# A change to a kernel

A Trainium2 kernel in raw Bass. Each change is traced through the code before it is run; then its result is given, and at the end why.

## The inputs

The reference program's inputs, by name, type and shape:

~~~text
L0_attn_hidden_states: float32 [8, 512, 512]
L0_attn_Wq: float32 [512, 2048]
L0_attn_Wk: float32 [512, 512]
L0_attn_Wv: float32 [512, 512]
L0_attn_Wo: float32 [2048, 512]
L0_ffn_router_w: float32 [32, 512]
L0_ffn_e_bias: float32 [32]
L0_ffn_W_gate: float32 [32, 512, 256]
L0_ffn_W_up: float32 [32, 512, 256]
L0_ffn_W_down: float32 [32, 256, 512]
L0_ffn_shared_gate: float32 [512, 512]
L0_ffn_shared_up: float32 [512, 512]
L0_ffn_shared_down: float32 [512, 512]
~~~

## The kernel

This version passes the check below. Parts that the changes do not touch are left out, as marked.

~~~python
from contextlib import ExitStack
import concourse.bass as bass
import numpy as np
from concourse import mybir
P = 128
F32 = mybir.dt.float32
BF16 = mybir.dt.bfloat16
FP16 = mybir.dt.float16
I32 = mybir.dt.int32
U32 = mybir.dt.uint32
ALU = mybir.AluOpType
ACT = mybir.ActivationFunctionType
AX_X = mybir.AxisListType.X
DM = 512
DC = DM // P
# ... lines 16 to 18 left out
DH = 128
HALF = DH // 2
SEQ = 512
NT = SEQ // P
# ... lines 23 to 29 left out
THREE = ((0, 0), (0, 1), (1, 0))
X_SCALE = 2.0 ** 10
W_SCALE = 2.0 ** 10
O_SCALE = 2.0 ** 8
def attention_phase(nc, x, w_q, w_k, w_v, w_o, consts, x2, acc, rows):
    B = x.shape[0]
    QK = (G + 1) * DH
    with ExitStack() as ctx:
        def sb(name, shape, dt=F32):
            return ctx.enter_context(nc.sbuf_tensor(name, shape, dt))
        def sem(name):
            return ctx.enter_context(nc.semaphore(name))
        wq = [sb(f"wq_{n}", [P, DC, HEADS * DH], FP16) for n in ("high", "low")]
        wkv = [sb(f"wkv_{n}", [P, DC, KV, 2 * DH], FP16) for n in ("high", "low")]
        wo = [sb(f"wo_{n}", [P, HEADS, DM], FP16) for n in ("high", "low")]
# ... lines 45 to 57 left out
        o_t = [sb(f"o_t_{n}", [P, G, SEQ], FP16) for n in ("high", "low")]
        x_in = sb("x_in", [P, NT, DM])
        x_acc = sb("x_acc", [P, NT, DM])
        x_t = [sb(f"x_t_{n}", [P, DC, SEQ], FP16) for n in ("high", "low")]
# ... lines 62 to 83 left out
        bn = sb("bn", [P, NT, 6])
# ... lines 85 to 89 left out
        tr_ps = [ctx.enter_context(nc.psum_tensor(f"tr_ps{n}", [P, 512], F32)) for n in range(2)]
# ... lines 91 to 95 left out
        w_high = sem("w_high")
        w_low = sem("w_low")
        masks_cast = sem("masks_cast")
        x_loaded = sem("x_loaded")
# ... lines 100 to 102 left out
        stats_step = sem("stats_step")
# ... lines 104 to 432 left out
        def _(dve):
# ... lines 434 to 466 left out
            def x_low(b, i, bank):
                dve.wait_ge(x_high_ready, NT * b + i + 1)
                nc.vector.scalar_tensor_tensor(out=x_t[1][:, :, i * P:(i + 1) * P],
                                               in0=bank[:].rearrange("p (c t) -> p c t", c=DC), scalar=X_SCALE,
                                               in1=x_t[0][:, :, i * P:(i + 1) * P], op0=ALU.mult,
                                               op1=ALU.subtract).then_inc(x_t_ready, 1)
# ... lines 473 to 561 left out
            def residual(c, b, g, tiles, bank=None):
                for i in tiles:
                    dve.wait_ge(projected, NT * c + PROJECTION.index(i) + 1)
                    if g:
                        dve.wait_ge(x2_added[i % 2], NT // 2 * c)
                    else:
                        dve.wait_ge(acc_loaded, 16 * (b + 1))
                    nc.vector.scalar_tensor_tensor(out=x_acc[:, i, :], in0=(bank or score_ps[i % 2])[:],
                                                   scalar=0.5 / (O_SCALE * W_SCALE), in1=x_acc[:, i, :], op0=ALU.mult,
                                                   op1=ALU.add).then_inc(x2_added[i % 2], 1)
# ... lines 572 to 637 left out
        def _(pe):
# ... lines 639 to 776 left out
            def unit(c, b, g, prepare, more):
# ... lines 778 to 780 left out
                held = c is not None and g > 0
# ... lines 782 to 843 left out
E_ = 32
GROUPS = 8
TOP_GROUPS = 3
K = 4
FF = 256
FC = FF // P
SH = 512
SC = SH // P
# ... lines 852 to 857 left out
def slot_tiles(cap):
    n = -(-cap // P)
    assert cap % n == 0
    return n, cap // n
AT_TOKEN = DM
# ... lines 863 to 877 stand in the diff
        return self.room[:, n, 0, :].rearrange("p (c i) -> p c i", c=DC)
    def up(self, n):
        return self.room[:, n, 1, :].rearrange("p (c i) -> p c i", c=DC)
    def down(self, n):
        return self.room[:, n, 2, :].rearrange("p (c d) -> p c d", c=FC)
# ... lines 883 to 894 stand in the diff
    cap = capacity(T)
    GE = E_ // GROUPS
    RING = 3
    PICK_STEPS = 19
    PLACE_STEPS = 9
    with ExitStack() as ctx:
        def sb(name, shape, dt=F32):
            return ctx.enter_context(nc.sbuf_tensor("r_" + name, shape, dt))
        def sem(name):
            return ctx.enter_context(nc.semaphore("r_" + name))
        ident = held.ident
        before = sb("before", [P, P])
# ... lines 907 to 912 left out
        which = sb("which", [P, E_])
# ... lines 914 to 928 stand in the diff
        rstd = sb("rstd", [P, NT])
# ... lines 930 to 957 left out
        tr_ps = [ctx.enter_context(nc.psum_tensor(f"r_tr_ps{n}", [P, 512], F32)) for n in range(2)]
        gate_ps = [ctx.enter_context(nc.psum_tensor(f"r_gate_ps{n}", [P, 512], F32)) for n in range(2)]
        up_ps = [ctx.enter_context(nc.psum_tensor(f"r_up_ps{n}", [P, 512], F32)) for n in range(2)]
        down_ps = gate_ps
# ... lines 962 to 967 left out
        shared_loaded = sem("shared_loaded")
# ... lines 969 to 975 stand in the diff
        h_step = sem("h_step")
        h_high_ready = sem("h_high_ready")
        h_low_ready = sem("h_low_ready")
        down_done = sem("down_done")
        summed = sem("summed")
        base_stored = sem("base_stored")
        stats_step = sem("stats_step")
        root_step = sem("root_step")
        newton_step = sem("newton_step")
        yn_ready = sem("yn_ready")
        yn_turned = sem("yn_turned")
        y_t_ready = sem("y_t_ready")
        y_high_ready = sem("y_high_ready")
# ... lines 989 to 998 left out
        token_copied = sem("token_copied")
# ... lines 1000 to 1010 stand in the diff
            for to, w in zip(raw, (shared_gate, shared_up, shared_down)):
                sp.dma_start(to, w.rearrange("(r p) n -> p r n", p=P)).then_inc(shared_loaded, 16)
            sp.dma_start(rw[:], router_w).then_inc(loaded, 16)
            sp.dma_start(bias[:], e_bias.partition_broadcast(P)).then_inc(loaded, 16)
            sp.dma_start(first[:], consts["first"].partition_broadcast(P)).then_inc(loaded, 16)
            sp.dma_start(which[:], consts["which"].partition_broadcast(P)).then_inc(loaded, 16)
# ... lines 1017 to 1045 stand in the diff
                    pool.wait_ge(down_done, NT * b)
                pool.wait_ge(h_high_ready, SC * b + f + 1)
                nc.gpsimd.tensor_tensor(h_part[1][:, f, :], h[:, f, :], h_part[0][:, f, :], ALU.subtract).then_inc(h_low_ready, 1)
            def copy_tokens(b):
                if b >= RING:
                    pool.wait_ge(scattered, ONE_SCATTER * (b - RING + 1))
                nc.gpsimd.tensor_copy(yn[b % RING][:, :, AT_TOKEN:AT_TOKEN + 1],
                                      token[:, b * NT:(b + 1) * NT].unsqueeze(2)).then_inc(token_copied, 1)
            def scatter(b, some):
                pool.wait_ge(rest_cleared, RING)
                pool.wait_ge(token_copied, b + 1)
                pool.wait_ge(yn_ready, NT * (b + 1))
                pool.wait_ge(slots_ready, b + 1)
                for n in some:
                    i, k = n // K, n % K
                    pool.indirect_dma_start(rows_dram, bass.IndirectOffsetOnAxis(ap=sk_i[:, i, k:k + 1], axis=0),
                                            yn[b % RING][:, i, :], None, bounds_check=E_ * cap - 1,
                                            oob_is_err=False).then_inc(scattered, 16)
            for n in range(RING):
                nc.gpsimd.memset(yn[n][:, :, AT_SLOTS + K:ROW], 0.0).then_inc(rest_cleared, 1)
            y_low(0)
            for b in range(B):
# ... lines 1068 to 1081 stand in the diff
            act.preload_act_table_set("natural_log_exp_and_others")
            def root(b):
                act.wait_ge(stats_step, (2 * NT + 1) * (b + 1))
                nc.scalar.activation(rstd[:], vpe[:], ACT.Ln).then_inc(root_step, 1)
                act.wait_ge(root_step, 2 * b + 1)
# ... lines 1087 to 1098 stand in the diff
                    for q in range(4):
                        m = 4 * n + q
                        act.wait_ge(w_turned, m + 1)
                        nc.scalar.activation(turned_w[n][0][:, :, q * P:(q + 1) * P], gate_ps[m % 2][:].rearrange("p (c t) -> p c t", c=4),
                                             ACT.Copy, scale=W_SCALE).then_inc(w_high_ready, 1)
# ... lines 1104 to 1107 left out
            def features(b):
                for i in range(NT):
                    act.wait_ge(yn_turned, NT * b + i + 1)
                    if b:
                        act.wait_ge(logits_done, b)
# ... lines 1113 to 1121 stand in the diff
                if m >= 2:
                    act.wait_ge(h_step, 2 * (m - 1))
                nc.scalar.activation(sig[:, f % 2, :], gate_ps[f % 2][:], ACT.Sigmoid, scale=1.0 / (X_SCALE * W_SCALE)).then_inc(sig_ready, 1)
            def h_high(b, f):
                act.wait_ge(h_step, 2 * (SC * b + f + 1))
                if b:
                    act.wait_ge(down_done, NT * b)
                nc.scalar.copy(h_part[0][:, f, :], h[:, f, :]).then_inc(h_high_ready, 1)
# ... lines 1130 to 1136 left out
            nc.scalar.copy(rw_t[:], tr_ps[0][:, 0:DC * E_].rearrange("p (c e) -> p c e", e=E_)).then_inc(rw_ready, 1)
            norm(0)
            weights_high()
            features(0)
# ... lines 1141 to 1165 stand in the diff
            pe.wait_ge(cast, 3)
            for d in range(DC):
                ins = nc.tensor.transpose(tr_ps[0][:, d * E_:(d + 1) * E_], rw[:, d * P:(d + 1) * P], ident[0:E_, 0:E_])
# ... lines 1169 to 1179 left out
            def turn(b):
                for i in range(NT):
                    pe.wait_ge(yn_ready, NT * b + i + 1)
                    if NT * b + i >= 2:
                        pe.wait_ge(y_high_ready, NT * b + i - 1)
                    for d in range(DC):
                        ins = nc.tensor.transpose(tr_ps[i % 2][:, d * P:(d + 1) * P], yn[b % RING][:, i, d * P:(d + 1) * P], ident[:])
                    ins.then_inc(yn_turned, 1)
# ... lines 1188 to 1206 left out
            def gate_up(b, f):
                m = SC * b + f
                if f < 2:
                    if b:
                        pe.wait_ge(summed, NT * b - 1 + f)
                        pe.wait_ge(h_step, 2 * SC * b)
                else:
                    pe.wait_ge(h_step, 2 * (m - 1))
                pe.wait_ge(y_low_ready, NT * (b + 1))
# ... lines 1216 to 1222 stand in the diff
                for f in chunks:
                    for n, (h_, w_) in enumerate(THREE):
                        ins = nc.tensor.matmul(down_ps[i % 2][:], h_part[h_][:, f, i * P:(i + 1) * P], sd[w_][:, f, :],
                                               start=(f == 0 and n == 0), stop=(f == SC - 1 and n == 2))
                if chunks[-1] == SC - 1:
                    ins.then_inc(down_done, 1)
# ... lines 1229 to 1265 stand in the diff
                for i in range(NT):
                    nc.vector.bn_aggr(mv[:, i, :], bn[:, i, :]).then_inc(stats_step, 1)
                dve.wait_ge(stats_step, base + 2 * NT)
                nc.vector.tensor_scalar(vpe[:], mv[:, :, 1], EPS, None, ALU.add).then_inc(stats_step, 1)
# ... lines 1270 to 1373 left out
            def silu_product(b, f):
                m = SC * b + f
                dve.wait_ge(sig_ready, m + 1)
                nc.vector.tensor_tensor(sig[:, f % 2, :], sig[:, f % 2, :], gate_ps[f % 2][:], ALU.mult).then_inc(h_step, 1)
                dve.wait_ge(h_step, 2 * m + 1)
                dve.wait_ge(up_done, m + 1)
                if b:
# ... lines 1381 to 1393 stand in the diff
            nc.vector.memset(ones_b[:], 1.0).then_inc(cast, 1)
            nc.vector.memset(seen[:], 0.0).then_inc(cast, 1)
# ... lines 1396 to 1410 left out
            best_groups(0)
# ... lines 1412 to 1418 stand in the diff
                    picks(0)
# ... lines 1420 to 1426 stand in the diff
                    placing(0)
                    slots(0)
# ... lines 1429 to 1442 stand in the diff
    XS = 4
    w_gate, w_up, w_down = w
    out_rows = out.rearrange("b t d -> (b t) d")
    with ExitStack() as ctx:
        def sb(name, shape, dt=F32):
            return ctx.enter_context(nc.sbuf_tensor("e_" + name, shape, dt))
        def sem(name):
            return ctx.enter_context(nc.semaphore("e_" + name))
        def sems(name, n):
            return [sem(f"{name}{i}") for i in range(n)]
        def banks(name):
            return [ctx.enter_context(nc.psum_tensor(f"e_{name}{n}", [P, 512], F32)) for n in range(2)]
# ... lines 1455 to 1459 left out
        yo = [sb(f"yo{n}", [ct, n_ct, DM]) for n in range(XS)]
        wg_part, wu_part, wd_part = ([[sb(f"{name}{n}_{part}", shape, FP16) for part in ("high", "low")] for n in range(2)]
                                     for name, shape in (("wg", [P, DC, FF]), ("wu", [P, DC, FF]), ("wd", [P, FC, DM])))
        xp_t = [[sb(f"xp_t{n}_{part}", [P, DC, cap], FP16) for part in ("high", "low")] for n in range(2)]
# ... lines 1464 to 1470 stand in the diff
        w_high = sem("w_high")
        w_low = sem("w_low")
        x_high_ready = sem("x_high_ready")
        h_high_ready = sem("h_high_ready")
        h_low_ready = sem("h_low_ready")
        mine_step = sem("mine_step")
        share_ready = sem("share_ready")
        added = sem("added")
        copied_out = sem("copied_out")
        turned = sem("turned")
        xp_ready = sem("xp_ready")
        gate_done = sem("gate_done")
        up_done = sem("up_done")
        sig_ready = sem("sig_ready")
# ... lines 1485 to 1491 stand in the diff
                          acc_dram[part].rearrange("(p r) d -> p (r d)", p=P)).then_inc(copied_out, 16)
        block = ctx.enter_context(nc.Block())
        @block.sync
        def _(sp):
            def load_x(e):
                if e >= XS:
                    sp.wait_ge(turned, n_ct * (e - XS + 1))
                    sp.wait_ge(share_ready, e - XS + 1)
# ... lines 1500 to 1511 stand in the diff
        def _(pool):
            def weigh(e):
                n = e % XS
                pool.wait_ge(x_loaded[n], 16 * (e // XS + 1))
# ... lines 1516 to 1525 left out
                nc.gpsimd.tensor_tensor(mine[n][:, :, 0:2], mine[n][:, :, 0:2], mine[n][:, :, 2:4], ALU.add).then_inc(mine_step, 1)
# ... lines 1527 to 1529 left out
            def add(e):
                n = e % XS
# ... lines 1532 to 1547 stand in the diff
            act.preload_act_table_set("sigmoid_and_others")
            def up_high(e):
                act.wait_ge(held.up_loaded[e % SETS], 32 * (e // SETS + 1))
                if e >= 2:
                    act.wait_ge(up_done, e - 1)
                for whole, part in ((held.gate(e % SETS), wg_part), (held.up(e % SETS), wu_part)):
                    nc.scalar.activation(part[e % 2][0][:], whole, ACT.Copy, scale=W_SCALE).then_inc(w_high, 1)
            def down_high(e):
                act.wait_ge(held.down_loaded[e % SETS], 16 * (e // SETS + 1))
                if e >= 2:
                    act.wait_ge(down_done, n_ct * (e - 1))
                nc.scalar.activation(wd_part[e % 2][0][:], held.down(e % SETS), ACT.Copy, scale=W_SCALE).then_inc(w_high, 1)
            def copy_turned(e):
                for j in range(n_ct):
                    act.wait_ge(turned, n_ct * e + j + 1)
                    nc.scalar.activation(xp_t[e % 2][0][:, :, j * ct:(j + 1) * ct],
                                         tr_ps[j % 2][:, 0:DC * ct].rearrange("p (c t) -> p c t", c=DC),
                                         ACT.Copy, scale=X_SCALE).then_inc(x_high_ready, 1)
            def copy_down(e):
                act.wait_ge(share_ready, e + 1)
                if e >= XS:
                    act.wait_ge(added, ONE_ADD * (e - XS + 1))
                for j in range(n_ct):
# ... lines 1571 to 1594 stand in the diff
        def _(dve):
            def low(part, whole, scale):
                return nc.vector.scalar_tensor_tensor(out=part[1], in0=whole, scalar=scale, in1=part[0], op0=ALU.mult,
                                                      op1=ALU.subtract)
            def up_low(e):
# ... lines 1600 to 1630 stand in the diff
        def _(pe):
            def turn(e):
                n = e % XS
                pe.wait_ge(x_loaded[n], 16 * (e // XS + 1))
                for j in range(n_ct):
                    if n_ct * e + j >= 2:
                        pe.wait_ge(xp_ready, n_ct * e + j - 1)
                    for d in range(DC):
                        ins = nc.tensor.transpose(tr_ps[j % 2][:, d * ct:(d + 1) * ct], xg[n][:, j, 0:DM].rearrange("p (q c) -> p c q", c=DC)[:, d, :],
                                                  ident[0:ct, 0:ct])
# ... lines 1641 to 1660 stand in the diff
                    for f in range(FC):
                        for m, (h_, w_) in enumerate(THREE):
                            ins = nc.tensor.matmul(down_ps[j % 2][0:ct, :], h_part[e % 2][h_][:, f, j * ct:(j + 1) * ct],
# ... lines 1664 to 1671 stand in the diff
                if e:
                    down(e - 1)
            down(E_ - 1)
# ... lines 1675 to 1685 left out
def host_constants2(T):
    cap = capacity(T)
# ... lines 1688 to 1703 left out
def block_kernel(nc, a, consts, out):
    x = a["L0_attn_hidden_states"]
    B = x.shape[0]
    T = B * SEQ
# ... lines 1708 to 1722 stand in the diff
        "L0_ffn_shared_down"]
def kernel(**inputs):
# ... lines 1725 to 1727 left out
    arrays, ins, consts = {}, {}, {}
    for name in _INS:
        a = np.ascontiguousarray(inputs[name])
        arrays[f"in_{name}_dram"] = a
        ins[name] = nc.dram_tensor(f"in_{name}_dram", a.shape, mybir.dt.from_np(a.dtype), kind="ExternalInput").ap()
    shape = inputs["L0_attn_hidden_states"].shape
    for name, a in host_constants2(shape[0] * shape[1]).items():
        arrays[f"const_{name}_dram"] = a
        consts[name] = nc.dram_tensor(f"const_{name}_dram", a.shape, mybir.dt.from_np(a.dtype), kind="ExternalInput").ap()
# ... lines 1737 to 1740 left out
~~~

## The check

Each version is built for the chip and then run in the instruction-level simulator with its race detector on. The run must end, and the outputs must be finite and agree with the reference within bounds. A version can fail by a data race, a semaphore race, a deadlock, NaN or inf, wrong values, a read of memory that it has not written, or a refusal by the build. The simulator fills memory that was never written with NaN and refuses most reads of bytes that still belong to an earlier tile. The race detector takes semaphore waits and drains, with what follows from them, as order. Queue order serves between TensorE's matmuls and transposes, except in the row-tile case below; on another engine it does not order a compute instruction's write after an earlier compute instruction's read, whatever the distance. It also counts as data races, when nothing orders them, two engines on one PSUM bank and 32-partition quadrant, reads included; two matmuls from different row tiles of one tiling mode into one bank and quadrant; and two Pool instructions in which different Q7 cores both read or both write the same 16 partitions, the cores being counted from each operand's start partition. A wait on an engine's compute instruction covers its earlier compute instructions. Most reads of SBUF or PSUM bytes last written under another tensor's name are refused, padding included.

## Change 1, to the kernel above

~~~diff
--- before.py
+++ after.py
@@ -863,15 +863,21 @@
 AT_WEIGHTS = DM + 1
 AT_SLOTS = AT_WEIGHTS + K
 ROW = DM + 16
-SETS = 5
+SETS = 4
+EARLY = 5
+PIECES = 2 * 4
+Y_RING = 5
 class Held:
-    def __init__(self, nc, ctx, cap):
+    def __init__(self, nc, ctx, cap, tokens):
         n_ct, ct = slot_tiles(cap)
         def sb(name, shape, dt=F32):
             return ctx.enter_context(nc.sbuf_tensor("held_" + name, shape, dt))
         self.room = sb("expert_w", [P, SETS, 3, DC * FF])
         self.ident = sb("ident", [P, P])
         self.own = sb("own", [ct, n_ct, E_])
+        self.token_i = sb("token_i", [P, tokens // P], I32)
+        self.shared_w = [[sb(f"w_t{n}_{part}", [P, 4, DM], FP16) for part in ("high", "low")] for n in range(3)]
+        self.y_part = [[sb(f"y{n}_{part}", [P, DC, SEQ], FP16) for part in ("high", "low")] for n in range(Y_RING)]
         self.up_loaded = [ctx.enter_context(nc.semaphore(f"expert_up_loaded{n}")) for n in range(SETS)]
         self.down_loaded = [ctx.enter_context(nc.semaphore(f"expert_down_loaded{n}")) for n in range(SETS)]
     def gate(self, n):
@@ -883,12 +889,14 @@
     def tail_room(self, n):
         flat = self.room[:, SETS - 2:SETS, :, :].rearrange("p n m w -> p (n m w)")
         return flat[:, n * 4 * DM:(n + 1) * 4 * DM].rearrange("p (r d) -> p r d", d=DM)
-def load_expert(eng, held, w_gate, w_up, w_down, e):
+def load_up(eng, held, w_gate, w_up, e):
     n = e % SETS
     eng.dma_start(held.gate(n), w_gate[e].rearrange("(p c) i -> p c i", p=P)).then_inc(held.up_loaded[n], 16)
     eng.dma_start(held.up(n), w_up[e].rearrange("(p c) i -> p c i", p=P)).then_inc(held.up_loaded[n], 16)
+def load_down(eng, held, w_down, e):
+    n = e % SETS
     eng.dma_start(held.down(n), w_down[e].rearrange("(p c) d -> p c d", p=P)).then_inc(held.down_loaded[n], 16)
-def routing_phase(nc, x2, router_w, e_bias, shared_gate, shared_up, shared_down, consts, acc_dram, rows_dram, held,
+def routing_phase(nc, x2, router_w, e_bias, shared_gate, shared_up, shared_down, consts, rows_dram, held,
                   w_gate, w_up, w_down):
     B = x2.shape[0]
     T = B * SEQ
@@ -914,15 +922,16 @@
         lower = sb("lower", [P, GROUPS, GROUPS])
         token = sb("token", [P, T // P])
         raw = [held.tail_room(n) for n in range(3)]
-        turned_w = [[sb(f"w_t{n}_{part}", [P, 4, DM], FP16) for part in ("high", "low")] for n in range(3)]
+        turned_w = held.shared_w
         sg, su, sd = turned_w
-        xr = [sb(f"xr{n}", [P, NT, DM]) for n in range(RING)]
+        xr = [sb(f"xr{n}", [P, NT, DM]) for n in range(2)]
         yn = [sb(f"yn{n}", [P, NT, ROW]) for n in range(RING)]
         sig = sb("sig", [P, 2, SEQ])
         h = sb("h", [P, SC, SEQ])
         h_part = [sb(f"h_{part}", [P, SC, SEQ], FP16) for part in ("high", "low")]
         y_t = sb("y_t", [P, DC, SEQ])
-        y_part = [[sb(f"y{n}_{part}", [P, DC, SEQ], FP16) for part in ("high", "low")] for n in range(2)]
+        y_part = held.y_part
+        x_sum = sb("x_sum", [P, NT, DM])
         bn = sb("bn", [P, NT, 6])
         mv = sb("mv", [P, NT, 2])
         vpe = sb("vpe", [P, NT])
@@ -969,7 +978,8 @@
         w_turned = sem("w_turned")
         w_high_ready = sem("w_high_ready")
         w_ready = sem("w_ready")
-        x_loaded = [sem(f"x_loaded{n}") for n in range(RING)]
+        x_loaded = [sem(f"x_loaded{n}") for n in range(2)]
+        x_sum_loaded = sem("x_sum_loaded")
         gate_done = sem("gate_done")
         up_done = sem("up_done")
         sig_ready = sem("sig_ready")
@@ -1000,11 +1010,16 @@
         scattered = sem("scattered")
         ALL_LOADS = 16 * 9
         ONE_SCATTER = 16 * NT * K
+        IN_STAGE = EARLY * PIECES // B
+        assert IN_STAGE * B == EARLY * PIECES and IN_STAGE >= 5
+        def place(b, n):
+            q = IN_STAGE * b + n
+            return q // PIECES, q % PIECES
         block = ctx.enter_context(nc.Block())
         @block.sync
         def _(sp):
             def load_x(b):
-                sp.dma_start(xr[b % RING][:], x2[b].rearrange("(i p) d -> p i d", p=P)).then_inc(x_loaded[b % RING], 16)
+                sp.dma_start(xr[b % 2][:], x2[b].rearrange("(i p) d -> p i d", p=P)).then_inc(x_loaded[b % 2], 16)
             load_x(0)
             for to, name in ((ident, "ident"), (before, "before")):
                 sp.dma_start(to[:], consts[name]).then_inc(loaded, 16)
@@ -1017,29 +1032,43 @@
             sp.dma_start(lower[:], consts["lower"].partition_broadcast(P)).then_inc(loaded, 16)
             sp.dma_start(token[:], consts["token"]).then_inc(loaded, 16)
             sp.dma_start(held.own[:], consts["own"]).then_inc(loaded, 16)
-            for b in range(1, min(RING, B)):
-                load_x(b)
+            if B > 1:
+                load_x(1)
+            def load_sum(q):
+                if q:
+                    sp.wait_ge(base_stored, 16 * q)
+                sp.dma_start(x_sum[:], x2[q].rearrange("(i p) d -> p i d", p=P)).then_inc(x_sum_loaded, 16)
+            def store_sum(q):
+                sp.wait_ge(summed, NT * (q + 1))
+                sp.dma_start(x2[q].rearrange("(i p) d -> p i d", p=P), x_sum[:]).then_inc(base_stored, 16)
+            load_sum(0)
             for b in range(B):
+                if b + 2 < B:
+                    sp.wait_ge(yn_ready, NT * (b + 1))
+                    load_x(b + 2)
                 if b == max(B - 3, 0):
                     sp.wait_ge(w_ready, 12)
                     for e in range(SETS):
-                        load_expert(sp, held, w_gate, w_up, w_down, e)
-                sp.wait_ge(summed, NT * (b + 1))
-                sp.dma_start(acc_dram[b * SEQ:(b + 1) * SEQ, :].rearrange("(i p) d -> p i d", p=P), xr[b % RING][:]).then_inc(base_stored, 16)
-                if b + RING < B:
-                    sp.wait_ge(base_stored, 16 * (b + 1))
-                    load_x(b + RING)
-            sp.wait_ge(base_stored, 16 * B)
+                        load_up(sp, held, w_gate, w_up, e)
+                        load_down(sp, held, w_down, e)
+                for n in range(IN_STAGE):
+                    q, part = place(b, n)
+                    if part == PIECES - 1:
+                        store_sum(q)
+                        if q + 1 < EARLY:
+                            load_sum(q + 1)
+            sp.wait_ge(base_stored, 16 * EARLY)
         @block.gpsimd
         def _(pool):
             pool.wait_ge(loaded, ALL_LOADS)
+            nc.gpsimd.tensor_copy(held.token_i[:], token[:])
             def y_low(b):
                 for i in range(NT):
                     t = slice(i * P, (i + 1) * P)
-                    if b >= 2:
-                        pool.wait_ge(up_done, SC * (b - 1))
+                    if b >= Y_RING:
+                        pool.wait_ge(up_done, SC * (b - Y_RING + 1))
                     pool.wait_ge(y_high_ready, NT * b + i + 1)
-                    nc.gpsimd.tensor_tensor(y_part[b % 2][1][:, :, t], y_t[:, :, t], y_part[b % 2][0][:, :, t],
+                    nc.gpsimd.tensor_tensor(y_part[b % Y_RING][1][:, :, t], y_t[:, :, t], y_part[b % Y_RING][0][:, :, t],
                                             ALU.subtract).then_inc(y_low_ready, 1)
             def h_low(b, f):
                 if b:
@@ -1068,14 +1097,11 @@
                 if b < B - 1:
                     y_low(b + 1)
                 copy_tokens(b)
-                h_low(b, 0)
-                scatter(b, range(0, 3))
-                h_low(b, 1)
-                scatter(b, range(3, 9))
-                h_low(b, 2)
-                scatter(b, range(9, 10))
-                h_low(b, 3)
-                scatter(b, range(10, NT * K))
+                for n, some in enumerate((range(0, 3), range(3, 8), range(8, 10), range(10, 12), range(12, NT * K))):
+                    q, part = place(b, n)
+                    if part < SC:
+                        h_low(q, part)
+                    scatter(b, some)
             pool.wait_ge(scattered, ONE_SCATTER * B)
         @block.scalar
         def _(act):
@@ -1087,12 +1113,12 @@
                 nc.scalar.activation(rstd[:], rstd[:], ACT.Exp, scale=-0.5).then_inc(root_step, 1)
             def norm(b):
                 act.wait_ge(newton_step, 9 * (b + 1))
-                act.wait_ge(x_loaded[b % RING], 16 * (b // RING + 1))
+                act.wait_ge(x_loaded[b % 2], 16 * (b // 2 + 1))
                 if b >= RING:
                     act.wait_ge(scattered, ONE_SCATTER * (b - RING + 1))
                     act.wait_ge(yn_turned, NT * (b - RING + 1))
                 for i in range(NT):
-                    nc.scalar.activation(yn[b % RING][:, i, 0:DM], xr[b % RING][:, i, :], ACT.Identity,
+                    nc.scalar.activation(yn[b % RING][:, i, 0:DM], xr[b % 2][:, i, :], ACT.Identity,
                                          scale=rstd[:, i:i + 1], bias=shift[:, i:i + 1]).then_inc(yn_ready, 1)
             def weights_high():
                 for n in range(3):
@@ -1113,9 +1139,9 @@
                         act.wait_ge(y_low_ready, NT * b)
                     turned = tr_ps[i % 2][:].rearrange("p (c t) -> p c t", c=DC)
                     nc.scalar.activation(y_t[:, :, i * P:(i + 1) * P], turned, ACT.Copy, scale=X_SCALE).then_inc(y_t_ready, 1)
-                    if b >= 2:
-                        act.wait_ge(up_done, SC * (b - 1))
-                    nc.scalar.activation(y_part[b % 2][0][:, :, i * P:(i + 1) * P], turned, ACT.Copy, scale=X_SCALE).then_inc(y_high_ready, 1)
+                    if b >= Y_RING:
+                        act.wait_ge(up_done, SC * (b - Y_RING + 1))
+                    nc.scalar.activation(y_part[b % Y_RING][0][:, :, i * P:(i + 1) * P], turned, ACT.Copy, scale=X_SCALE).then_inc(y_high_ready, 1)
             def gate_sigmoid(b, f):
                 m = SC * b + f
                 act.wait_ge(gate_done, m + 1)
@@ -1141,25 +1167,32 @@
             router(0)
             if B > 1:
                 norm(1)
+            def sigmoid_of(b, n):
+                q, part = place(b, n)
+                if part < SC:
+                    gate_sigmoid(q, part)
+            def high_of(b, n):
+                q, part = place(b, n)
+                if part < SC:
+                    h_high(q, part)
             for b in range(B):
-                gate_sigmoid(b, 0)
+                sigmoid_of(b, 0)
                 if b + 1 < B:
                     features(b + 1)
-                h_high(b, 0)
-                gate_sigmoid(b, 1)
+                high_of(b, 0)
+                sigmoid_of(b, 1)
                 if b + 2 < B:
                     act.preload_act_table_set("natural_log_exp_and_others")
                     root(b + 2)
                     act.preload_act_table_set("sigmoid_and_others")
-                h_high(b, 1)
+                high_of(b, 1)
                 if b + 1 < B:
                     router(b + 1)
                 if b + 2 < B:
                     norm(b + 2)
-                gate_sigmoid(b, 2)
-                h_high(b, 2)
-                gate_sigmoid(b, 3)
-                h_high(b, 3)
+                for n in range(2, IN_STAGE):
+                    sigmoid_of(b, n)
+                    high_of(b, n)
         @block.tensor
         def _(pe):
             pe.wait_ge(loaded, ALL_LOADS)
@@ -1216,7 +1249,7 @@
                 for w, ps, done in ((sg, gate_ps, gate_done), (su, up_ps, up_done)):
                     for d in range(DC):
                         for n, (y_, w_) in enumerate(THREE):
-                            ins = nc.tensor.matmul(ps[f % 2][:], w[w_][:, d, f * P:(f + 1) * P], y_part[b % 2][y_][:, d, :],
+                            ins = nc.tensor.matmul(ps[f % 2][:], w[w_][:, d, f * P:(f + 1) * P], y_part[b % Y_RING][y_][:, d, :],
                                                    start=(d == 0 and n == 0), stop=(d == DC - 1 and n == 2))
                     ins.then_inc(done, 1)
             def down(b, i, chunks):
@@ -1229,37 +1262,36 @@
             turn(0)
             logits(0)
             pe.wait_ge(w_ready, 12)
+            def piece(b, n):
+                q, part = place(b, n)
+                if part < SC:
+                    gate_up(q, part)
+                else:
+                    i = part - SC
+                    pe.wait_ge(h_low_ready, SC * (q + 1))
+                    if i >= 2:
+                        pe.wait_ge(summed, NT * q + i - 1)
+                    down(q, i, range(SC))
             for b in range(B):
-                gate_up(b, 0)
+                piece(b, 0)
                 if b + 1 < B:
                     turn(b + 1)
                 if b:
                     places(b)
-                gate_up(b, 1)
+                piece(b, 1)
                 if not b:
                     places(b)
                 if b + 1 < B:
                     logits(b + 1)
-                gate_up(b, 2)
-                gate_up(b, 3)
-                pe.wait_ge(h_low_ready, SC * b + 3)
-                pe.wait_ge(h_step, 2 * (SC * b + 2) + 1)
-                down(b, 0, (0, 1, 2))
-                pe.wait_ge(h_step, 2 * (SC * b + 3) + 1)
-                down(b, 1, (0, 1, 2))
-                pe.wait_ge(h_low_ready, SC * (b + 1))
-                down(b, 0, (3,))
-                down(b, 1, (3,))
-                for i in (2, 3):
-                    pe.wait_ge(summed, NT * b + i - 1)
-                    down(b, i, (0, 1, 2, 3))
+                for n in range(2, IN_STAGE):
+                    piece(b, n)
         @block.vector
         def _(dve):
             def statistics(b):
                 base = (2 * NT + 1) * b
-                dve.wait_ge(x_loaded[b % RING], 16 * (b // RING + 1))
+                dve.wait_ge(x_loaded[b % 2], 16 * (b // 2 + 1))
                 for i in range(NT):
-                    nc.vector.bn_stats(bn[:, i, :], xr[b % RING][:, i, :]).then_inc(stats_step, 1)
+                    nc.vector.bn_stats(bn[:, i, :], xr[b % 2][:, i, :]).then_inc(stats_step, 1)
                 dve.wait_ge(stats_step, base + NT)
                 if b:
                     dve.wait_ge(newton_step, 9 * b)
@@ -1381,13 +1413,18 @@
                     dve.wait_ge(h_low_ready, SC * b)
                 nc.vector.scalar_tensor_tensor(out=h[:, f, :], in0=sig[:, f % 2, :], scalar=O_SCALE / (X_SCALE * W_SCALE) ** 2,
                                                in1=up_ps[f % 2][:], op0=ALU.mult, op1=ALU.mult).then_inc(h_step, 1)
-            def residual(b, i):
+            def residual(q, i):
                 if i == 0:
-                    dve.wait_ge(x_loaded[b % RING], 16 * (b // RING + 1))
-                    dve.wait_ge(yn_ready, NT * (b + 1))
-                dve.wait_ge(down_done, NT * b + i + 1)
-                nc.vector.scalar_tensor_tensor(out=xr[b % RING][:, i, :], in0=down_ps[i % 2][:], scalar=1.0 / (O_SCALE * W_SCALE),
-                                               in1=xr[b % RING][:, i, :], op0=ALU.mult, op1=ALU.add).then_inc(summed, 1)
+                    dve.wait_ge(x_sum_loaded, 16 * (q + 1))
+                dve.wait_ge(down_done, NT * q + i + 1)
+                nc.vector.scalar_tensor_tensor(out=x_sum[:, i, :], in0=down_ps[i % 2][:], scalar=1.0 / (O_SCALE * W_SCALE),
+                                               in1=x_sum[:, i, :], op0=ALU.mult, op1=ALU.add).then_inc(summed, 1)
+            def piece(b, n):
+                q, part = place(b, n)
+                if part < SC:
+                    silu_product(q, part)
+                else:
+                    residual(q, part - SC)
             statistics(0)
             dve.wait_ge(loaded, ALL_LOADS)
             nc.vector.tensor_copy(before_b[:], before[:]).then_inc(cast, 1)
@@ -1412,7 +1449,7 @@
             for b in range(B):
                 if b:
                     placing(b)
-                silu_product(b, 0)
+                piece(b, 0)
                 if b:
                     slots(b)
                 else:
@@ -1420,7 +1457,7 @@
                     count_picks(0)
                 if b + 2 < B:
                     statistics(b + 2)
-                silu_product(b, 1)
+                piece(b, 1)
                 if b + 2 < B:
                     refine(b + 2)
                 if not b:
@@ -1429,14 +1466,14 @@
                 if b + 1 < B:
                     group_scores(b + 1)
                     best_groups(b + 1)
-                silu_product(b, 2)
+                piece(b, 2)
                 if b + 1 < B:
                     picks(b + 1)
-                silu_product(b, 3)
+                piece(b, 3)
                 if b + 1 < B:
                     count_picks(b + 1)
-                for i in range(NT):
-                    residual(b, i)
+                for n in range(4, IN_STAGE):
+                    piece(b, n)
 def expert_phase(nc, T, w, rows_dram, acc_dram, out, held):
     cap = capacity(T)
     n_ct, ct = slot_tiles(cap)
@@ -1464,7 +1501,14 @@
         sig = [sb(f"sig{n}", [P, FC, cap]) for n in range(2)]
         h = [sb(f"h{n}", [P, FC, cap]) for n in range(2)]
         h_part = [[sb(f"h{n}_{part}", [P, FC, cap], FP16) for part in ("high", "low")] for n in range(2)]
-        tr_ps, gate_ps, up_ps, down_ps = banks("tr_ps"), banks("gate_ps"), banks("up_ps"), banks("down_ps")
+        tr_ps, down_ps = banks("tr_ps"), banks("down_ps")
+        gate_ps, up_ps, wide_ps, wider_ps = (ctx.enter_context(nc.psum_tensor(f"e_{name}", [P, 512], F32))
+                                            for name in ("gate_ps", "up_ps", "wide_ps", "wider_ps"))
+        s_sig = sb("s_sig", [P, SEQ])
+        s_h = sb("s_h", [P, SEQ])
+        s_part = [sb(f"s_{part}", [P, SC, SEQ], FP16) for part in ("high", "low")]
+        s_out = sb("s_out", [P, NT, DM])
+        sg, su, sd = held.shared_w
         def by_chunk(bank):
             return bank[:, 0:FC * cap].rearrange("p (c t) -> p c t", c=FC)
         x_loaded = sems("x_loaded", XS)
@@ -1485,7 +1529,27 @@
         h_step = sem("h_step")
         down_done = sem("down_done")
         yo_ready = sem("yo_ready")
+        s_gate_done = sem("s_gate_done")
+        s_up_done = sem("s_up_done")
+        s_sig_ready = sem("s_sig_ready")
+        s_step = sem("s_step")
+        s_high_ready = sem("s_high_ready")
+        s_low_ready = sem("s_low_ready")
+        s_down_done = sem("s_down_done")
+        s_out_ready = sem("s_out_ready")
+        s_added = sem("s_added")
         ONE_ADD = 16 * n_ct
+        LATE = (T // SEQ - EARLY) * PIECES
+        ONE_SEQUENCE = 16 * NT
+        assert LATE * 4 == E_ * 3
+        def late_pieces(e):
+            return [(n // PIECES, n % PIECES) for n in range(3 * (e + 1) // 4, 3 * (e + 2) // 4) if n < LATE]
+        def late_adds(e):
+            return sum(part == PIECES - 1 for o in range(e + 1) for _, part in late_pieces(o))
+        def up_count(e):
+            return 3 * e + 1 if e else 2
+        def down_count(e):
+            return min(3 * e + 5, 3 * E_)
         def copy_half(eng, n):
             part = slice(n * T // 2, (n + 1) * T // 2)
             eng.dma_start(out_rows[part].rearrange("(p r) d -> p (r d)", p=P),
@@ -1500,12 +1564,18 @@
                 sp.dma_start(xg[e % XS][:], rows_dram[e * cap:(e + 1) * cap, :].rearrange("(j p) d -> p j d", p=ct)).then_inc(x_loaded[e % XS], 16)
             for e in range(XS):
                 load_x(e)
+            def load_weights(e):
+                sp.wait_ge(w_low, up_count(e - SETS))
+                load_up(sp, held, w_gate, w_up, e)
+                sp.wait_ge(w_low, down_count(e - SETS))
+                load_down(sp, held, w_down, e)
+            load_weights(SETS)
             for e in range(XS, E_):
-                if e + 1 >= SETS and e + 1 < E_:
-                    sp.wait_ge(w_low, 3 * (e + 1 - SETS + 1))
-                    load_expert(sp, held, w_gate, w_up, w_down, e + 1)
+                if SETS < e + 1 < E_:
+                    load_weights(e + 1)
                 load_x(e)
             sp.wait_ge(added, ONE_ADD * E_)
+            sp.wait_ge(s_added, ONE_SEQUENCE * late_adds(E_ - 1))
             copy_half(sp, 0)
             sp.wait_ge(copied_out, 32)
         @block.gpsimd
@@ -1532,16 +1602,39 @@
                 pool.wait_ge(share_ready, e + 1)
                 if e:
                     pool.wait_ge(added, ONE_ADD * e)
+                    if late_adds(e):
+                        pool.wait_ge(s_added, ONE_SEQUENCE * late_adds(e))
                 pool.wait_ge(yo_ready, n_ct * (e + 1))
                 for j in range(n_ct):
                     pool.indirect_dma_start(acc_dram, bass.IndirectOffsetOnAxis(ap=goal[n][:, j:j + 1], axis=0), yo[n][:, j, :], None,
                                             bounds_check=T + cap - 1, oob_is_err=True, compute_op=ALU.add).then_inc(added, 16)
+            def s_low(q, f):
+                m = SC * q + f
+                pool.wait_ge(s_high_ready, m + 1)
+                if q:
+                    pool.wait_ge(s_down_done, NT * q)
+                nc.gpsimd.tensor_tensor(s_part[1][:, f, :], s_h[:], s_part[0][:, f, :], ALU.subtract).then_inc(s_low_ready, 1)
+            def s_add(q, experts):
+                pool.wait_ge(added, ONE_ADD * experts)
+                pool.wait_ge(s_out_ready, NT * (q + 1))
+                for i in range(NT):
+                    n = NT * (EARLY + q) + i
+                    pool.indirect_dma_start(acc_dram, bass.IndirectOffsetOnAxis(ap=held.token_i[:, n:n + 1], axis=0), s_out[:, i, :], None,
+                                            bounds_check=T + cap - 1, oob_is_err=True, compute_op=ALU.add).then_inc(s_added, 16)
             for e in range(2):
                 weigh(e)
             for e in range(E_):
-                if e + 2 < E_:
-                    weigh(e + 2)
-                add(e)
+                for q, part in late_pieces(e):
+                    if part < SC:
+                        s_low(q, part)
+                if e:
+                    if e + 1 < E_:
+                        weigh(e + 1)
+                    add(e - 1)
+                for q, part in late_pieces(e):
+                    if part == PIECES - 1:
+                        s_add(q, e)
+            add(E_ - 1)
             pool.wait_ge(added, ONE_ADD * E_)
         @block.scalar
         def _(act):
@@ -1571,24 +1664,46 @@
                     act.wait_ge(down_done, n_ct * e + j + 1)
                     nc.scalar.activation(yo[e % XS][:, j, :], down_ps[j % 2][0:ct, :], ACT.Copy,
                                          scale=share[e % XS][:, j:j + 1]).then_inc(yo_ready, 1)
+            def s_piece(q, part):
+                if part < SC:
+                    m = SC * q + part
+                    act.wait_ge(s_gate_done, m + 1)
+                    if m:
+                        act.wait_ge(s_step, 2 * m)
+                    nc.scalar.activation(s_sig[:], wide_ps[:], ACT.Sigmoid, scale=1.0 / (X_SCALE * W_SCALE)).then_inc(s_sig_ready, 1)
+                    act.wait_ge(s_step, 2 * (m + 1))
+                    if q:
+                        act.wait_ge(s_down_done, NT * q)
+                    nc.scalar.copy(s_part[0][:, part, :], s_h[:]).then_inc(s_high_ready, 1)
+                else:
+                    i = part - SC
+                    act.wait_ge(s_down_done, NT * q + i + 1)
+                    if q:
+                        act.wait_ge(s_added, ONE_SEQUENCE * q)
+                    nc.scalar.activation(s_out[:, i, :], (wide_ps, wider_ps)[i % 2][:], ACT.Copy,
+                                         scale=1.0 / (O_SCALE * W_SCALE)).then_inc(s_out_ready, 1)
             up_high(0)
             copy_turned(0)
             for e in range(E_):
-                down_high(e)
                 if e + 1 < E_:
                     up_high(e + 1)
-                    copy_turned(e + 1)
+                for q, part in late_pieces(e):
+                    s_piece(q, part)
                 act.wait_ge(gate_done, e + 1)
                 if e >= 2:
                     act.wait_ge(h_step, 2 * (e - 1))
-                nc.scalar.activation(sig[e % 2][:], by_chunk(gate_ps[e % 2]), ACT.Sigmoid,
+                nc.scalar.activation(sig[e % 2][:], by_chunk(gate_ps), ACT.Sigmoid,
                                      scale=1.0 / (X_SCALE * W_SCALE)).then_inc(sig_ready, 1)
+                down_high(e)
+                if e + 1 < E_:
+                    copy_turned(e + 1)
+                act.wait_ge(h_step, 2 * (e + 1))
+                nc.scalar.copy(h_part[e % 2][0][:], h[e % 2][:]).then_inc(h_high_ready, 1)
                 if e:
                     copy_down(e - 1)
-                act.wait_ge(h_step, 2 * (e + 1))
-                nc.scalar.copy(h_part[e % 2][0][:], h[e % 2][:]).then_inc(h_high_ready, 1)
             copy_down(E_ - 1)
             act.wait_ge(added, ONE_ADD * E_)
+            act.wait_ge(s_added, ONE_SEQUENCE * late_adds(E_ - 1))
             copy_half(act, 1)
             act.wait_ge(copied_out, 32)
         @block.vector
@@ -1600,31 +1715,45 @@
                 if e >= 2:
                     dve.wait_ge(up_done, e - 1)
                 for m, (whole, part) in enumerate(((held.gate(e % SETS), wg_part), (held.up(e % SETS), wu_part))):
-                    dve.wait_ge(w_high, 3 * e + m + 1)
+                    dve.wait_ge(w_high, up_count(e) - 1 + m)
                     low([t[:] for t in part[e % 2]], whole, W_SCALE).then_inc(w_low, 1)
             def down_low(e):
                 if e >= 2:
                     dve.wait_ge(down_done, n_ct * (e - 1))
-                dve.wait_ge(w_high, 3 * e + 3)
+                dve.wait_ge(w_high, down_count(e))
                 low([t[:] for t in wd_part[e % 2]], held.down(e % SETS), W_SCALE).then_inc(w_low, 1)
             def x_low(e):
                 for j in range(n_ct):
                     dve.wait_ge(x_high_ready, n_ct * e + j + 1)
                     low([t[:, :, j * ct:(j + 1) * ct] for t in xp_t[e % 2]],
                         tr_ps[j % 2][:, 0:DC * ct].rearrange("p (c t) -> p c t", c=DC), X_SCALE).then_inc(xp_ready, 1)
+            def s_product(q, f):
+                m = SC * q + f
+                dve.wait_ge(s_sig_ready, m + 1)
+                nc.vector.tensor_tensor(s_sig[:], s_sig[:], wide_ps[:], ALU.mult).then_inc(s_step, 1)
+                dve.wait_ge(s_step, 2 * m + 1)
+                dve.wait_ge(s_up_done, m + 1)
+                if m:
+                    dve.wait_ge(s_low_ready, m)
+                nc.vector.scalar_tensor_tensor(out=s_h[:], in0=s_sig[:], scalar=O_SCALE / (X_SCALE * W_SCALE) ** 2,
+                                               in1=wider_ps[:], op0=ALU.mult, op1=ALU.mult).then_inc(s_step, 1)
             up_low(0)
             x_low(0)
             for e in range(E_):
-                down_low(e)
                 if e + 1 < E_:
                     up_low(e + 1)
-                    x_low(e + 1)
+                for q, part in late_pieces(e):
+                    if part < SC:
+                        s_product(q, part)
                 dve.wait_ge(sig_ready, e + 1)
-                nc.vector.tensor_tensor(sig[e % 2][:], sig[e % 2][:], by_chunk(gate_ps[e % 2]), ALU.mult).then_inc(h_step, 1)
+                nc.vector.tensor_tensor(sig[e % 2][:], sig[e % 2][:], by_chunk(gate_ps), ALU.mult).then_inc(h_step, 1)
                 dve.wait_ge(h_step, 2 * e + 1)
                 dve.wait_ge(up_done, e + 1)
                 nc.vector.scalar_tensor_tensor(out=h[e % 2][:], in0=sig[e % 2][:], scalar=H_SCALE / (X_SCALE * W_SCALE) ** 2,
-                                               in1=by_chunk(up_ps[e % 2]), op0=ALU.mult, op1=ALU.mult).then_inc(h_step, 1)
+                                               in1=by_chunk(up_ps), op0=ALU.mult, op1=ALU.mult).then_inc(h_step, 1)
+                down_low(e)
+                if e + 1 < E_:
+                    x_low(e + 1)
                 dve.wait_ge(h_high_ready, e + 1)
                 nc.vector.tensor_tensor(h_part[e % 2][1][:], h[e % 2][:], h_part[e % 2][0][:], ALU.subtract).then_inc(h_low_ready, 1)
         @block.tensor
@@ -1641,20 +1770,20 @@
                     ins.then_inc(turned, 1)
             def gate_up(e):
                 pe.wait_ge(xp_ready, n_ct * (e + 1))
-                pe.wait_ge(w_low, 3 * e + 2)
-                if e >= 2:
-                    pe.wait_ge(h_step, 2 * (e - 1))
+                pe.wait_ge(w_low, up_count(e))
+                if e:
+                    pe.wait_ge(h_step, 2 * e)
                 for w_part, ps, done in ((wg_part, gate_ps, gate_done), (wu_part, up_ps, up_done)):
                     for f in range(FC):
                         for d in range(DC):
                             for m, (x_, w_) in enumerate(THREE):
-                                ins = nc.tensor.matmul(ps[e % 2][:, f * cap:(f + 1) * cap], w_part[e % 2][w_][:, d, :].rearrange("p (q f) -> p f q", f=FC)[:, f, :],
+                                ins = nc.tensor.matmul(ps[:, f * cap:(f + 1) * cap], w_part[e % 2][w_][:, d, :].rearrange("p (q f) -> p f q", f=FC)[:, f, :],
                                                        xp_t[e % 2][x_][:, d, :], start=(d == 0 and m == 0),
                                                        stop=(d == DC - 1 and m == 2))
                     ins.then_inc(done, 1)
             def down(e):
                 pe.wait_ge(h_low_ready, e + 1)
-                pe.wait_ge(w_low, 3 * e + 3)
+                pe.wait_ge(w_low, down_count(e))
                 for j in range(n_ct):
                     if n_ct * e + j >= 2:
                         pe.wait_ge(yo_ready, n_ct * e + j - 1)
@@ -1664,8 +1793,39 @@
                                                    wd_part[e % 2][w_][:, f, :], start=(f == 0 and m == 0),
                                                    stop=(f == FC - 1 and m == 2))
                     ins.then_inc(down_done, 1)
-            turn(0)
+            def s_gate_up(q, f):
+                m = SC * q + f
+                if m:
+                    pe.wait_ge(s_step, 2 * m)
+                if q and f == 0:
+                    pe.wait_ge(s_out_ready, NT * q)
+                y = held.y_part[(EARLY + q) % Y_RING]
+                for w_part, ps, done in ((sg, wide_ps, s_gate_done), (su, wider_ps, s_up_done)):
+                    for d in range(DC):
+                        for n, (y_, w_) in enumerate(THREE):
+                            ins = nc.tensor.matmul(ps[:], w_part[w_][:, d, f * P:(f + 1) * P], y[y_][:, d, :],
+                                                   start=(d == 0 and n == 0), stop=(d == DC - 1 and n == 2))
+                    ins.then_inc(done, 1)
+            def s_down(q, i):
+                pe.wait_ge(s_low_ready, SC * (q + 1))
+                pe.wait_ge(s_step, 2 * SC * (q + 1))
+                if i >= 2:
+                    pe.wait_ge(s_out_ready, NT * q + i - 1)
+                for f in range(SC):
+                    for n, (h_, w_) in enumerate(THREE):
+                        ins = nc.tensor.matmul((wide_ps, wider_ps)[i % 2][:], s_part[h_][:, f, i * P:(i + 1) * P], sd[w_][:, f, :],
+                                               start=(f == 0 and n == 0), stop=(f == SC - 1 and n == 2))
+                ins.then_inc(s_down_done, 1)
+            def s_piece(q, part):
+                if part < SC:
+                    s_gate_up(q, part)
+                else:
+                    s_down(q, part - SC)
             for e in range(E_):
+                for q, part in late_pieces(e):
+                    s_piece(q, part)
+                if not e:
+                    turn(0)
                 gate_up(e)
                 if e + 1 < E_:
                     turn(e + 1)
@@ -1708,15 +1868,15 @@
     cap = capacity(T)
     def scratch(name, shape, dt=F32):
         return nc.dram_tensor(name, shape, dt, kind="Internal").ap()
-    x2 = scratch("x2", [B, SEQ, DM])
-    acc = scratch("acc", [B * SEQ + cap, DM])
+    acc = scratch("acc", [T + cap, DM])
+    x2 = acc[0:T, :].rearrange("(b t) d -> b t d", b=B)
     rows = scratch("rows", [E_ * cap, ROW])
     attention_phase(nc, x, a["L0_attn_Wq"], a["L0_attn_Wk"], a["L0_attn_Wv"], a["L0_attn_Wo"], consts, x2, acc, rows)
     with ExitStack() as ctx:
-        held = Held(nc, ctx, cap)
+        held = Held(nc, ctx, cap, T)
         w = [a[f"L0_ffn_W_{name}"] for name in ("gate", "up", "down")]
         routing_phase(nc, x2, a["L0_ffn_router_w"], a["L0_ffn_e_bias"], a["L0_ffn_shared_gate"], a["L0_ffn_shared_up"],
-                      a["L0_ffn_shared_down"], consts, acc, rows, held, *w)
+                      a["L0_ffn_shared_down"], consts, rows, held, *w)
         expert_phase(nc, T, w, rows, acc, out, held)
 _INS = ["L0_attn_hidden_states", "L0_attn_Wq", "L0_attn_Wk", "L0_attn_Wv", "L0_attn_Wo", "L0_ffn_router_w",
         "L0_ffn_e_bias", "L0_ffn_W_gate", "L0_ffn_W_up", "L0_ffn_W_down", "L0_ffn_shared_gate", "L0_ffn_shared_up",
~~~

### Trace

1. Hunks in order.
- Constants and `Held`: SETS 5→4; adds EARLY=5, PIECES=8, Y_RING=5; `token_i`, `shared_w` and five `y_part` pairs become held.
- `load_expert` is split into `load_up` and `load_down`.
- Routing buffers: `xr` 3→2, new `x_sum`, `x_sum_loaded`, `place`.
- Routing SP: two-slot loads, `load_sum`/`store_sum` into x2.
- Routing Pool, ACT, PE and DVE: shared-expert work becomes five pieces per stage.
- Expert phase: `gate_ps` and `up_ps` become single banks, plus `wide_ps` and `wider_ps`; `s_*` buffers and semaphores; new weight order and counts; late pieces and `s_add`.
- Driver: x2 becomes a view of `acc`.

2. Constants. `assert LATE * 4 == E_ * 3` needs LATE=24, so (T/512−5)*8=24 and B=8. IN_STAGE=40/8=5, which matches Pool's five ranges (0-3, 3-8, 8-10, 10-12, 12-16). The input list gives B=8 as well. `tail_room` spans 2*3*1024=6144 floats and needs 3*2048=6144, so it fits in sets 2 and 3.

3. Is there space?
- Held: room 49152, ident 512, own about 256, token_i 128, shared_w 24576, y_part 40960. Sum 115584 B.
- Expert phase, with n_ct=2: xg 16896, yo 16384, weight parts 24576, `s_*` 20480, and 80·cap for xp_t, sig, h and h_part.
- Total 193920+80·cap, plus small tiles. The Trainium skill's SBUF page gives about 208 KiB (212992 B), so cap up to about 238 fits. The bank slice `FC * cap` only shows cap≤256, and `capacity` is left out. A cap of 160 gives 206720.
- Routing: 115584+78592=194176 plus unseen small tiles.

Neither total can be closed; a residual risk stays.
- PSUM: 2+2+4=8 banks in the expert phase, exactly the space.

4. Do two `xr` slots suffice? SP stage b waits `yn_ready, NT*(b+1)` before `load_x(b+2)`. `norm(b)` is ACT's read, and it waited for `newton_step`, which follows DVE's `bn_stats`. The residual no longer reads `xr`. Each x_loaded semaphore has one load in flight. Closed.

5. Does `store_sum(q)` overwrite x2 rows still to be read? It waits `summed, NT*(q+1)`. DVE reached those after `statistics(q)` had waited for `load_x(q)`, and after `x_sum_loaded, 16*(q+1)`. Both reads have landed. `load_sum(q+1)` waits `base_stored, 16*(q+1)` before reusing x_sum. Rows of sequences 5-7 keep x2 and receive shared output later. The spare rows `T..T+cap` depend on `attention_phase`, whose acc lines are left out; it still receives acc.

6. Can SP starve DVE? Piece 8q+7 falls in stages 1, 3, 4, 6, 7. In stage 1 SP issues `load_x(3)` first, then waits summed≥4. DVE reaches that at piece(1,2), before `statistics(4)`. The weight load at stage 5 waits only for w_ready. No cycle.

7. y ring. Sequences 5, 6, 7 overwrite slots 0, 1, 2 after up_done 4, 8, 12. `features(7)` is in stage 6, while sequence 2's gate_up pieces 16-19 are in stage 3. Pool has the same wait. Slots 0-2 are thus intact for `held.y_part[(EARLY + q) % Y_RING]`.

8. Routing PSUM. `gate_up(q,0)` waits summed≥4q−1, so `residual(q-1,2)` has left bank 0; f=1 waits 4q. `down(q,0)` lost its h_step waits: is bank 0 still being read? `h_low_ready, SC*(q+1)` comes from Pool after h_high_ready, which ACT raises after `h_step, 2*(SC*b+f+1)`. All silu reads are finished. i≥2 waits 4q+i−1. Closed.

9. Stage order, middle and last.
- Stage 2 has parts 2,3,4,5,6. PE's third piece waits h_low(1,3), which Pool runs after scatters that need slots(2). PE issued places(2) before piece 1, so slots can finish.
- Stage 7 has part 3 at n=0. PE piece 1 waits h_low(4,3), the first Pool piece; there is no features(8).
- Stage 1 has part 7 at n=2 and part 0 at n=3: Pool's `down_done, NT` is met by the previous PE piece.

No cycle appears. The bodies of `logits`, `places` and `slots` are left out.

10. Weight counts. DVE order is up_low(0)=2, up_low(1)=4, down_low(0)=5, up_low(2)=7, down_low(1)=8. `up_count`: 2, 4, 7. `down_count`: 5, 8. At the end up_low(31)=94, down_low(30)=95, down_low(31)=96=min(98,96). ACT increments w_high in the same order. SP waits up_count(e−4) and down_count(e−4), covering both DVE's reads and ACT's, since DVE waited for w_high. In SP's loop `load_weights(5)` waits 8, produced in DVE iteration 1, and load_x(4) is wanted in PE iteration 3. No cycle.

11. Iteration 0. PE: s_gate_up(0,0) has no step wait, then turn(0), gate_up(0), turn(1). ACT: up_high(0), copy_turned(0), up_high(1), s_piece, sigmoid, down_high(0), copy_turned(1). DVE: up_low(0), x_low(0), up_low(1), s_product, products, down_low(0) needing w_high 5, x_low(1). Each wait has an earlier source.

12. Single expert banks. `gate_up(e)` waits `h_step, 2*e`, so both DVE products of e−1 are done, and ACT's sigmoid before them. sig, h and h_part keep two slots. Is DVE's h write at e ordered after its own read in h_low(e−2)? PE's down(e−2) waited h_low_ready e−1 before gate_up(e), and DVE waits up_done e+1. Closed. The moved copy_turned(e+1) follows `up_done, e` taken in up_high(e+1), so gate_up(e−1) has released its xp_t slot.

13. Late pieces: `range(3*(e+1)//4, 3*(e+2)//4)` gives 0 at e=0, 1 at e=1, 2 at e=2, none at e=3, and 23 at e=30. All 24 run, at most one per iteration.
- wide/wider: s_gate_up waits s_step 2m, and s_out_ready 4q at f=0. s_down i≥2 waits 4q+i−1.
- s_h: DVE waits s_low_ready m, and Pool had waited for ACT's copy.
- s_part: ACT and Pool wait s_down_done 4q.
- s_out: ACT waits s_added 64q.

All closed.

14. Accumulating DMAs. The skill's DMA page says an accumulate beside another access to the same bytes loses writes, and that indices within one DMA must be unique. `s_add(q,e)` waits added for e experts, and add(e−1) was just issued, so none is outstanding. `add(e)` waits s_added for late_adds(e); the s_adds are at e=9, 20, 30. The four DMAs of one sequence name disjoint tokens, provided const token is n*P+p; that line is left out. SP's and ACT's copies wait for 192 in all. `token_i` is written by Pool in the routing block after its load, then read after that block ends.

15. Pool order: weigh(e+1) before add(e−1) keeps the old distance of two. add(e−1) waits for copy_down(e−1) at the end of ACT iteration e, which depends on no later Pool work.

16. No fault was found in the printed lines. The riskiest new access is `s_add` into acc beside the expert adds; it is closed by `pool.wait_ge(added, ONE_ADD * experts)` and the s_added wait in `add`. The remaining doubts are SBUF space and the unseen spare-row clearing. The forecast is a pass.

Verdict before the run: it passes the check (chance of passing: 79 in 100).

### Result

The version passed the check. It also gave the right result on a Trainium2 chip.

## Why change 1 passed

A near version failed with a data race:

~~~text
PsumBankConflict: PSUM bank conflict (core 0): PE WRITE(e_wider_ps) and the earlier Activation READ(e_wider_ps) both use PSUM bank 7, partitions 0-31, and nothing orders them: the earlier instruction is Activation instruction #3272 and engine PE is only synchronized with Activation instructions through #3269.
Prior Instruction I-42276 : ACT Activation wait:S[e_s_down_done]>=4 out=[dt.float32@e_s_out_set+1536:[[2048, 128], [1, 512]]] in=[dt.float32@e_wider_ps_set:[[512, 128], [1, 512]], 0, 0.000003814697265625, 0] func=ActivationFunctionType.Copy  update:S[e_s_out_ready]++1
[cut]
~~~

From that version to this one:

~~~diff
--- before.py
+++ after.py
@@ -1798,6 +1798,6 @@
                 if m:
                     pe.wait_ge(s_step, 2 * m)
-                if q and f < 2:
-                    pe.wait_ge(s_out_ready, NT * q - 1 + f)
+                if q and f == 0:
+                    pe.wait_ge(s_out_ready, NT * q)
                 y = held.y_part[(EARLY + q) % Y_RING]
                 for w_part, ps, done in ((sg, wide_ps, s_gate_done), (su, wider_ps, s_up_done)):
~~~

The tight place is the reuse of the two shared-expert banks. `s_down` for i = 3 writes `wider_ps`, and ACT evacuates it into `s_out[:, 3, :]`. The next sequence's `s_gate_up(q, 0)` fills both banks in one call: `wide_ps` with the gate and `wider_ps` with the up product. Its first call must therefore wait for all four evacuations, which `pe.wait_ge(s_out_ready, NT * q)` does.

The near version waited for `NT * q - 1 + f`. At q = 1, f = 0 that is 3, which covers only i = 0, 1, 2. The message names the uncovered read: ACT waits `e_s_down_done>=4`, writes `e_s_out_set+1536` (3 · 512, so i = 3) and reads `e_wider_ps_set`. The PE write is named by tensor and bank, `PE WRITE(e_wider_ps)`, but its instruction is not printed; in PE's order the next matmuls into `wider_ps` after that `s_down` are the up matmuls of `s_gate_up(1, 0)`. The wait for 4 at f = 1 came too late.

The same split is sound in routing: `gate_up` uses `gate_ps[f % 2]`, and `down_ps = gate_ps`, so f = 0 touches only the bank of i = 2, and `summed` at `NT * b - 1` covers it. The up products have banks of their own.

The deciding rule, that two engines may not use one bank and quadrant unordered, stands in the message and in the Trainium skill's PSUM page, which calls a collision a hardware error. The near version on a chip: not run.

The trace in hindsight. Step 13 decided it: "s_out_ready 4q at f=0" is the line that the near version lacks, though the step closes it in a clause and does not say that f = 0 writes both banks. Step 16 names `s_add` as the riskiest access instead. Recounted: 115584, 193920 + 80·cap, 194176, the late pieces at e = 9, 20, 30, and 192 all hold. Steps 3, 5, 9 and 14 rest partly on left-out lines (`capacity`, small tiles, the spare rows, `logits`/`places`/`slots`, the token constant). The result settles the doubts on space, on the spare rows and on a cycle, for the tested inputs.

To carry over. When a staggered release count is carried from paired banks to single banks shared by two products, list every bank that the first call writes, and check that its wait covers the last reader of each.
